# A change to a kernel

A Trainium2 kernel in raw Bass. Each change is traced through the code before it is run; then its result is given, and at the end why.

## The inputs

From the reference program:

~~~python
kernel_name = 'mk_gnn_ffn_d1_gnn_r64_582a8c'
~~~

The reference program's inputs, by name, type and shape:

~~~text
x: float32 [50000, 256]
src: int32 [12500]
dst: int32 [12500]
L0_gnn_W: float32 [512, 256]
L0_gnn_b: float32 [256]
L0_ffn_W_fx: float32 [256, 512]
L0_ffn_b_fx: float32 [512]
L0_ffn_W_x: float32 [256, 512]
L0_ffn_b_x: float32 [512]
L0_ffn_W_slice: float32 [64, 64]
L0_ffn_b_slice: float32 [64]
L0_ffn_W_q: float32 [64, 64]
L0_ffn_W_k: float32 [64, 64]
L0_ffn_W_v: float32 [64, 64]
L0_ffn_W_out: float32 [512, 256]
L0_ffn_b_out: float32 [256]
L0_ffn_temperature: float32 [1, 8, 1, 1]
~~~

## The kernel

This version passes the check below. Parts that the changes do not touch are left out, as marked.

~~~python
from contextlib import ExitStack
import concourse.bass as bass
from concourse import mybir
F32 = mybir.dt.float32
F32R = mybir.dt.float32r
BF16 = mybir.dt.bfloat16
I32 = mybir.dt.int32
ALU = mybir.AluOpType
ACT = mybir.ActivationFunctionType
AX = mybir.AxisListType.X
P = 128
D = 256
NODES = 50000
EDGES = 12500
HEADS, HD, SLICES = 8, 64, 64
HG = HEADS * SLICES
KC = D // P
HC = HG // P
TILES = 4
GROUP = P * TILES
GROUPS = -(-NODES // GROUP)
LAST_ROWS = (NODES - (GROUPS - 1) * GROUP) // TILES
assert (NODES - (GROUPS - 1) * GROUP) % TILES == 0
PAIRS = GROUPS * 2
SLOTS2 = 6
CHUNKS = -(-EDGES // P)
SLOTS = CHUNKS * P
TAIL_EDGES = EDGES - (CHUNKS - 1) * P
NO_NODE = 1 << 17
SKIP = 1 << 20
LN_EPS = 1e-5
NORM_EPS = 1e-12
SCALE = HD ** -0.5
# ... lines 34 to 43 stand in the diff
    for s in range(full * unroll, items + lag):
        step(s // unroll, s % unroll)
def inside(n, total):
    return not isinstance(n, int) or 0 <= n < total
def row(view, n):
    return view[bass.ds(n, 1)].rearrange("a p d -> (a p) d")
def flat(ap):
    return ap.rearrange("p t d -> p (t d)")
def build(nc, x, src, dst, gW, gb, W_fx, b_fx, W_x, b_x, W_slice, b_slice, W_q, W_k, W_v, W_out, b_out,
          temperature, out):
    with ExitStack() as ctx:
        def sb(name, shape, dt=F32, stack=ctx):
            return stack.enter_context(nc.sbuf_tensor(name, shape, dt))
        def sem(name):
            return ctx.enter_context(nc.semaphore(name))
        gated = {nc.gpsimd: sem("pool_gates"), nc.vector: sem("vector_gates"),
                 nc.scalar: sem("scalar_gates")}
        def gate(engine):
            engine.sem_inc(gated[engine], 1)
        ctx.enter_context(nc.allow_non_contiguous_dma("broadcast rows of the small weights"))
        bank = [ctx.enter_context(nc.psum_tensor(f"bank{i}", [P, 512], F32)) for i in range(8)]
        e_src = nc.dram_tensor("e_src", (SLOTS, 1), I32).ap()
        e_dst = nc.dram_tensor("e_dst", (SLOTS + P, 1), I32).ap()
# ... lines 67 to 70 left out
        x_g = x[0:full].rearrange("(g p j) d -> g p (j d)", p=P, j=TILES)
        x_last = x[full:NODES].rearrange("(p j) d -> p (j d)", j=TILES)
        out_g = out[0:full].rearrange("(g p j) d -> g p (j d)", p=P, j=TILES)
        out_last = out[full:NODES].rearrange("(p j) d -> p (j d)", j=TILES)
        nbr_g = nbr.rearrange("(g p j) d -> g p (j d)", p=P, j=TILES)
        x1_g = x1_s.rearrange("(g p j) d -> g p (j d)", p=P, j=TILES)
        ident = sb("ident", [P, P])
        ident_r = sb("ident_r", [P, P], F32R)
        ones_bf = sb("ones_bf", [P, P], BF16)
        W1H = sb("W1H", [P, KC, D], F32R)
        W1L = sb("W1L", [P, KC, D], F32R)
        W2 = sb("W2", [P, KC, D])
        CH = sb("CH", [P, KC, HG], F32R)
        CL = sb("CL", [P, KC, HG], F32R)
        bias_z = sb("bias_z", [P, D], BF16)
        bo_part = sb("bo_part", [P, D])
        WfxA = sb("WfxA", [P, KC, HG])
# ... lines 88 to 90 left out
        wo = sb("wo", [HD, HEADS, D])
        pick_last = sb("pick_last", [P, P])
        last_row = sb("last_row", [P, 1])
        fill = sb("fill", [P, TILES, D])
        minus_half = sb("minus_half", [P, 6])
        with ExitStack() as stage:
            PIECE = SLOTS // 4
            w1 = sb("w1", [P, KC, D], stack=stage)
            wx = sb("wx", [P, KC, HG], stack=stage)
            wxT = sb("wxT", [HD, HEADS, D], stack=stage)
            wxC = sb("wxC", [HD, HEADS, D + 1], stack=stage)
            hot = sb("hot", [1, P], stack=stage)
            ones_f = sb("ones_f", [P, P], stack=stage)
            ws = sb("ws", [HD, SLICES], stack=stage)
            bxT = sb("bxT", [HD, HEADS], stack=stage)
            bs = sb("bs", [P, SLICES], stack=stage)
            tinv = sb("tinv", [P, HEADS], stack=stage)
            tclip = sb("tclip", [P, HEADS], stack=stage)
            c_f = sb("c_f", [P, KC, HG], stack=stage)
            bo_f = sb("bo_f", [P, D], stack=stage)
# ... lines 111 to 113 left out
            wfx_mid = sb("wfx_mid", [P, HG], stack=stage)
            dst_r = sb("dst_r", [CHUNKS, P], I32, stack=stage)
            nxt_r = sb("nxt_r", [CHUNKS, P], I32, stack=stage)
            src_r = sb("src_r", [CHUNKS, P], I32, stack=stage)
# ... lines 118 to 129 left out
            before = sb("before", [P, PIECE], stack=stage)
# ... lines 131 to 136 left out
            small = sem("small_weights_in")
            big = sem("big_weights_in")
            bfx_in = sem("bfx_in")
            edges_in = sem("edges_in")
            filled = sem("pads_filled")
            kept = sem("edges_kept")
            again = sem("sorted_edges_in")
            consts = sem("constants_set")
            selected = sem("constants_selected")
# ... lines 146 to 151 stand in the diff
            fx_sub = sem("wfx_less_middle")
            down_ready = sem("down_ready")
            down_turned = sem("down_turned")
            flag_ready = sem("flag_ready")
            raw_rows = sem("raw_rows")
            raw_turned = sem("raw_turned")
            raw_ready = sem("raw_columns")
            sorted_rows = sem("sorted_rows")
            sorted_turned = sem("sorted_turned")
            order_done = sem("order_done")
# ... lines 162 to 189 left out
            fill_in = sem("fill_in")
            written = [sem(f"fill_written{i}") for i in range(2)]
            fills_done = sem("fills_done")
            bias_ready = sem("bias_z_ready")
# ... lines 194 to 203 left out
            spread = sem("keys_spread")
            masks = sem("masks_ready")
            summed = sem("sums_done")
            total_ready = sem("totals_ready")
# ... lines 208 to 214 left out
            by_chunk = e_dst[0:SLOTS].rearrange("(c i) a -> c (i a)", i=P)
            block = stage.enter_context(nc.Block())
            @block.sync
            def _(sp):
                def edge_rows(tile, source, shift, done):
                    whole = (CHUNKS - 1) * P
                    sp.dma_start(tile[0:CHUNKS - 1, :],
                                 source[shift:whole + shift].rearrange("(c i) -> c i", i=P)).then_inc(done, 16)
                    sp.dma_start(tile[CHUNKS - 1:CHUNKS, 0:TAIL_EDGES - shift],
                                 source[whole + shift:EDGES].rearrange("(c i) -> c i", c=1)).then_inc(done, 16)
                sp.wait_ge(filled, 3)
                edge_rows(dst_r, dst, 0, edges_in)
                edge_rows(nxt_r, dst, 1, edges_in)
                edge_rows(src_r, src, 0, edges_in)
# ... lines 229 to 239 stand in the diff
                        sp.wait_ge(written[j], turn * 16)
                        sp.sem_inc(fills_done, 1)
                    if inside(turn * 2 + j, GROUPS):
                        sp.dma_start(row(nbr_g, turn * 2 + j), flat(fill[:, :, :])).then_inc(written[j], 16)
                run_steps(sp, GROUPS, 2, 2, 1, fill_step)
                for i in range(4):
                    sp.wait_ge(scattered_rows[i], 16 * len(range(i, CHUNKS, 4)))
            @block.scalar
            def _(act):
                for t in range(TILES):
                    act.dma_start(fill[:, t, :], gb.partition_broadcast(P)).then_inc(fill_in, 16)
                act.dma_start(ws[:, :], W_slice).then_inc(small, 16)
                act.dma_start(bxT[:, :], b_x.rearrange("(h d) -> d h", d=HD)).then_inc(small, 16)
                act.dma_start(bs[:, :], b_slice.partition_broadcast(P)).then_inc(small, 16)
                act.dma_start(tinv[:, :], temperature.rearrange("a h b c -> (a h b c)").partition_broadcast(P)).then_inc(small, 16)
                act.dma_start(bo_f[:, :], b_out.partition_broadcast(P)).then_inc(small, 16)
                act.dma_start(WfxA[:, 0, :], W_fx[0:P]).then_inc(small, 16)
                act.dma_start(WfxA[0:P - 1, 1, :], W_fx[P + 1:D]).then_inc(small, 16)
                act.dma_start(WfxA[P - 1:P, 1, :], b_fx.rearrange("(a n) -> a n", a=1)).then_inc(small, 16)
                act.dma_start(wfx_mid[:, :], W_fx[P:P + 1].rearrange("a n -> (a n)").partition_broadcast(P)).then_inc(small, 16)
                act.dma_start(wq[:, :], W_q).then_inc(small, 16)
# ... lines 261 to 271 stand in the diff
                                   ACT.Copy).then_inc(wx_copied, 1)
                def step(turn, j):
                    n = turn * U + j - 5
                    if inside(n, CHUNKS):
                        r, m = (j - 5) % 4, (j - 5) % 2
                        at_least(act, mean_ready, n - 3)
                        act.wait_ge(summed, n + 1)
                        act.activation(total[:, r, :], bank[2 + m][:, 0:D + 2], ACT.Copy).then_inc(total_ready, 1)
# ... lines 280 to 301 left out
                run_steps(act, CHUNKS, 8, U, 2, step)
                act.wait_ge(fx_sub, 2)
                act.dma_start(WfxA[P - 1:P, 1, :], b_fx.rearrange("(a n) -> a n", a=1)).then_inc(bfx_in, 16)
                act.wait_ge(small, 13 * 16)
                act.wait_ge(bfx_in, 16)
            @block.gpsimd
            def _(pool):
                pool.memset(dst_r[:, :], NO_NODE).then_inc(filled, 1)
                pool.memset(nxt_r[:, :], NO_NODE).then_inc(filled, 1)
                pool.memset(src_r[:, :], 0).then_inc(filled, 1)
                pool.memset(ident[:, :], 0.0).then_inc(consts, 1)
# ... lines 313 to 316 left out
                pool.memset(ones_f[:, :], 1.0).then_inc(consts, 1)
                pool.memset(hot[0:1, 0:P - 1], 0.0).then_inc(consts, 1)
                pool.memset(hot[0:1, P - 1:P], 1.0).then_inc(consts, 1)
                pool.wait_ge(consts, 8)
                pool.affine_select(out=ident[:, :], in_=ident[:, :], compare_op=ALU.not_equal, fill=1.0,
                                   base=0, pattern=[[-1, P]], channel_multiplier=1).then_inc(selected, 1)
                pool.affine_select(out=pick_last[:, :], in_=pick_last[:, :], compare_op=ALU.not_equal, fill=1.0,
# ... lines 324 to 333 stand in the diff
                        pool.iota(edge_id[:, q, :], [[P, CHUNKS]], base=-q * PIECE, channel_multiplier=1,
                                  allow_small_or_imprecise_dtypes=True).then_inc(fall_iota, 1)
                    for q in range(4):
                        pool.dma_start(all_i[:, :], e_dst[q * PIECE:(q + 1) * PIECE].rearrange("n a -> (n a)").partition_broadcast(P)).then_inc(all_in, 16)
                        pool.wait_ge(ranked, q + 1)
                    pool.memset(spare[:, 0:1], 0.0).then_inc(chunks_scattered, 1)
                    with pool.Fori(0, CHUNKS) as c:
                        pool.wait_ge(ranked, c + 5)
                        gate(pool)
                        pool.indirect_dma_start(e_dst[0:SLOTS, :], bass.IndirectOffsetOnAxis(ap=rank_i[:, 0:1], axis=0),
                                                moved[:, 0:1], None).then_inc(scattered, 16)
                        pool.indirect_dma_start(e_src, bass.IndirectOffsetOnAxis(ap=rank_i[:, 0:1], axis=0),
                                                moved[:, 1:2], None).then_inc(scattered, 16)
# ... lines 347 to 352 stand in the diff
                def step(turn, j):
                    n = turn * U + j
                    if inside(n, CHUNKS):
                        at_least(pool, xe_ready, n - 7)
                        pool.wait_ge(indexed, n + 1)
# ... lines 358 to 375 left out
                run_steps(pool, CHUNKS, 9, U, 2, step)
            @block.vector
            def _(v):
                done = [0]
                def then(instruction):
                    instruction.then_inc(step, 1)
                    done[0] += 1
                    v.wait_ge(step, done[0])
                def split_bias(b_f, b_rows):
                    then(v.tensor_copy(part[:, 0, :], b_f))
                    then(v.tensor_tensor(rest[:, 0, :], b_f, part[:, 0, :], ALU.subtract))
                    then(v.tensor_copy(part[:, 1, :], rest[:, 0, :]))
                    then(v.tensor_tensor(rest[:, 1, :], rest[:, 0, :], part[:, 1, :], ALU.subtract))
                    then(v.tensor_copy(part[:, 2, :], rest[:, 1, :]))
                    then(v.tensor_scalar(acc[:, 0, :], part[:, 0, :], ident[:, 0:1], None, ALU.mult))
                    then(v.scalar_tensor_tensor(acc[:, 1, :], part[:, 1, :], ident[:, 1:2], acc[:, 0, :],
                                                ALU.mult, ALU.add))
                    return v.scalar_tensor_tensor(b_rows[:, :], part[:, 2, :], ident[:, 2:3], acc[:, 1, :],
                                                  ALU.mult, ALU.add)
                v.wait_ge(edges_in, 6 * 16)
                v.tensor_copy(rows_f[:, 0, :], dst_r[:, :])
                v.tensor_copy(rows_f[:, 1, :], src_r[:, :]).then_inc(raw_rows, 1)
                then(v.tensor_copy(rows_f[:, 2, :], nxt_r[:, :]))
                then(v.tensor_tensor(down[:, :], rows_f[:, 2, :], rows_f[:, 0, :], ALU.is_lt))
                v.reduce_max(down_c[:, :], down[:, :], AX).then_inc(down_ready, 1)
                v.wait_ge(down_turned, 1)
                then(v.reduce_max(flag_f[:, :], bank[7][0:1, 0:CHUNKS], AX))
                v.tensor_copy(flag[:, :], flag_f[:, :]).then_inc(flag_ready, 1)
                v.wait_ge(raw_turned, 1)
                v.tensor_copy(raw[:, 0, :], bank[4][:, 0:CHUNKS]).then_inc(raw_ready, 1)
                then(v.tensor_copy(raw[:, 1, :], bank[4][:, P:P + CHUNKS]))
                v.wait_ge(flag_ready, 1)
                unsorted = v.value_load(flag[0:1, 0:1], min_val=0, max_val=1)
                with v.If(unsorted > 0):
# ... lines 410 to 414 left out
                    with v.Fori(0, CHUNKS) as c:
                        for q in range(4):
                            v.tensor_scalar(place[:, :], before[:, :], edge_id[:, q, bass.ds(c, 1)], -0.5,
                                            ALU.is_lt, ALU.mult).then_inc(counted, 1)
                            v.wait_ge(counted, c * 13 + 3 * q + 1)
                            v.tensor_tensor(place[:, :], place[:, :], all_f[:, q, :], ALU.add).then_inc(counted, 1)
                            v.wait_ge(counted, c * 13 + 3 * q + 2)
                            v.tensor_scalar(place[:, :], place[:, :], raw[:, 0, bass.ds(c, 1)], 0.0,
                                            ALU.is_lt, ALU.add, accum_out=rank4[:, q:q + 1]).then_inc(counted, 1)
                            v.wait_ge(counted, c * 13 + 3 * q + 3)
                        v.reduce_sum(rank_f[:, :], rank4[:, :], AX).then_inc(counted, 1)
                        v.wait_ge(counted, c * 13 + 13)
                        v.wait_ge(chunks_scattered, c + 1)
                        gate(v)
                        v.tensor_copy(moved[:, 0:1], raw[:, 0, bass.ds(c, 1)])
# ... lines 430 to 438 stand in the diff
                v.wait_ge(sorted_turned, 1)
                v.tensor_copy(src_i[:, :], bank[5][:, P:P + CHUNKS])
                v.tensor_copy(keys[:, :, 0], bank[5][:, 0:CHUNKS])
                v.memset(keys[:, 0:1, 1], 0.0)
                v.tensor_copy(key_col[:, :], bank[5][:, 0:CHUNKS])
                v.tensor_scalar(need_f[:, :], bank[7][0:1, P:P + CHUNKS], 1.0 / GROUP, 1.5, ALU.mult, ALU.add)
                then(v.tensor_copy(nxt_c[:, :], bank[5][:, 2 * P:2 * P + CHUNKS]))
                v.tensor_tensor(same[:, :], nxt_c[:, :], key_col[:, :], ALU.is_equal)
                v.tensor_scalar(need_f[:, :], need_f[:, :], float(GROUPS), None, ALU.min)
                then(v.tensor_scalar(keys[:, 1:CHUNKS, 1], key_col[:, 0:CHUNKS - 1], 1.0, last_row[:, 0:1],
                                     ALU.add, ALU.mult))
                v.tensor_copy(need_i[:, :], need_f[:, :])
                v.tensor_scalar(keys[:, :, 1], keys[:, :, 1], -1.0, None, ALU.add)
                then(v.scalar_tensor_tensor(tgt_f[:, :], same[:, :], float(SKIP), key_col[:, :], ALU.mult, ALU.add))
                then(v.tensor_copy(tgt_i[:, :], tgt_f[:, :]))
                def edge_step(turn, j):
# ... lines 455 to 466 left out
                    if inside(n, CHUNKS):
# ... lines 468 to 470 left out
                        v.tensor_tensor(equal[:, q, :, :], bank[m][:, 0:P].unsqueeze(1).to_broadcast([P, 2, P]),
                                        key[:, (j - 3) % 8, :].unsqueeze(2).to_broadcast([P, 2, P]),
                                        ALU.is_equal).then_inc(masks, 1)
# ... lines 474 to 480 left out
                    if inside(n, CHUNKS):
                        r, m = (j - 6) % 4, (j - 6) % 2
                        at_least(v, mean_ready, n - 1)
                        v.wait_ge(total_ready, n + 1)
                        v.reciprocal(r_count[:, m:m + 1], total[:, r, D:D + 1]).then_inc(count_ready, 1)
                    n = turn * U + j - 2
                    if inside(n, CHUNKS):
                        r = (j - 2) % 8
                        v.wait_ge(e_aggr, n + 1)
                        v.tensor_scalar(e_var[:, r:r + 1], e_mv[:, r, 1:2], LN_EPS, None, ALU.add).then_inc(e_eps, 1)
                    n = turn * U + j - 4
                    if inside(n, CHUNKS):
# ... lines 493 to 496 left out
                        v.tensor_scalar(xe[:, r, 0:D], xg[:, r8, :], e_mv[:, r8, 0:1], e_rstd[:, r8:r8 + 1],
                                        ALU.subtract, ALU.mult).then_inc(xe_ready, 1)
                    n = turn * U + j - 8
                    if inside(n, CHUNKS):
                        r = j % 4
                        at_least(v, scattered_rows[r], (turn * 2 + (j - 8) // 4) * 16)
# ... lines 503 to 533 stand in the diff
                pe.wait_ge(raw_rows, 1)
                for i in range(2):
                    last = pe.transpose(bank[4][:, i * P:i * P + CHUNKS], rows_f[:, i, :], ident[0:CHUNKS, 0:CHUNKS])
                last.then_inc(raw_turned, 1)
                pe.wait_ge(down_ready, 1)
                pe.transpose(bank[7][0:1, 0:CHUNKS], down_c[:, :], ident[0:CHUNKS, 0:CHUNKS]).then_inc(down_turned, 1)
                pe.wait_ge(sorted_rows, 1)
                for i in range(3):
                    pe.transpose(bank[5][:, i * P:i * P + CHUNKS], rows_f[:, i, :], ident[0:CHUNKS, 0:CHUNKS])
                pe.transpose(bank[7][0:1, P:P + CHUNKS], rows_f[:, 0, P - 1:P],
                             ident[0:CHUNKS, 0:CHUNKS]).then_inc(sorted_turned, 1)
                pe.wait_ge(big, 3 * 16)
                for h in range(HEADS):
                    for k in range(KC):
                        last = pe.transpose(bank[h // 2][0:HD, (h % 2) * D + k * P:(h % 2) * D + (k + 1) * P],
                                            wx[:, k, h * HD:(h + 1) * HD], ident[:, :])
                    if h % 2:
# ... lines 551 to 557 stand in the diff
                        r, m = (j - 5) % 4, (j - 5) % 2
                        first = isinstance(n, int) and n == 0
                        at_least(pe, total_ready, n)
                        pe.wait_ge(masks, n + 1)
                        pe.wait_ge(xe_ready, n + 1)
                        last = pe.matmul(bank[2 + m][:, 0:D + 2], equal[:, r, 0, :], xe[:, r, :], start=True, stop=first)
# ... lines 564 to 568 left out
                    if inside(n, CHUNKS):
                        pe.wait_ge(indexed, n + 1)
                        at_least(pe, masks, n - 1)
                        pe.matmul(bank[(j - 2) % 2][:, 0:P], key[:, (j - 2) % 8, 0:1].to_broadcast([P, P]), ident[:, :],
                                  start=True, stop=True).then_inc(spread, 1)
                    n = turn * U + j - 7
                    if inside(n, CHUNKS):
# ... lines 576 to 578 left out
                        for k in range(KC):
                            last = pe.transpose(bank[4 + m][:, k * P:(k + 1) * P], mean[:, m, k * P:(k + 1) * P],
                                                ident[:, :])
                        last.then_inc(mean_turned, 1)
                    n = turn * U + j - 8
                    if inside(n, CHUNKS):
                        m = j % 2
                        pe.wait_ge(meanT_ready, n + 1)
                        at_least(pe, product_ready, n - 1)
                        pe.matmul(bank[6 + m][:, 0:D], ones_bf[:, :], bias_z[:, :], start=True, stop=False)
                        for k in range(KC):
# ... lines 590 to 608 stand in the diff
            bn1 = sb("bn1", [P, 2, 2, 6], stack=stage)
            mv1 = sb("mv1", [P, 2, 2, 2], stack=stage)
            xH = sb("xH", [P, 2, 2 * D], F32R, stack=stage)
            xL = sb("xL", [P, 2, 2 * D], F32R, stack=stage)
            xTH = sb("xTH", [P, 2, 2 * D], F32R, stack=stage)
# ... lines 614 to 620 left out
            x1 = sb("x1", [P, 4, TILES, D], stack=stage)
# ... lines 622 to 628 left out
            top = sb("top", [P, 2, 2 * HEADS], stack=stage)
            e = sb("e", [P, 2, 2 * HG], stack=stage)
            esum = sb("esum", [P, 2, 2 * HEADS], stack=stage)
            erec = sb("erec", [P, 2, 2 * HEADS], stack=stage)
# ... lines 633 to 676 left out
            NORM, VAR1, VAR2 = slice(0, 2), slice(2, 4), slice(4, 6)
# ... lines 678 to 681 left out
            def heads(ap):
                return ap.rearrange("p (h g) -> p h g", g=SLICES)
            @block.sync
            def _(sp):
                def step(turn, j):
                    g = turn * U + j
                    if inside(g, GROUPS):
                        r = j % 4
                        at_least(sp, x1_ready, 2 * g - 6)
                        if isinstance(g, int) and g == GROUPS - 1:
                            sp.dma_start(flat(xs[0:LAST_ROWS, r]), x_last).then_inc(x_in[r], 16)
                        else:
                            sp.dma_start(flat(xs[:, r]), row(x_g, g)).then_inc(x_in[r], 16)
                        sp.dma_start(flat(ns[:, r]), row(nbr_g, g)).then_inc(x_in[r], 16)
                    g = turn * U + j - 3
                    if inside(g, GROUPS):
                        r = (j - 3) % 4
                        sp.wait_ge(x1_ready, 2 * g + 2)
                        sp.dma_start(row(x1_g, g), flat(x1[:, r])).then_inc(x1_out[r], 16)
                    for t in range(2):
                        n = (turn * U + j - 5) * 2 + t
                        if inside(n, PAIRS):
                            r = ((j - 5) * 2 + t) % 4
                            sp.wait_ge(wT_ready, 2 * n + 2)
                            sp.dma_start(row(wT_s, n), wT[:, r, :]).then_inc(wT_out[r], 16)
                run_steps(sp, GROUPS, 5, U, 1, step)
                for i in range(4):
                    sp.wait_ge(x1_out[i], 16 * len(range(i, GROUPS, 4)))
                    sp.wait_ge(wT_out[i], 16 * len(range(i, PAIRS, 4)))
            @block.gpsimd
            def _(pool):
# ... lines 713 to 715 left out
                def step(turn, j):
                    n = turn * U + j - 5
                    if inside(n, PAIRS):
                        pool.wait_ge(yH_ready, n + 1)
                        pool.tensor_tensor(yL[:, (j - 5) % 8, :, 0:D], y[:, (j - 5) % 2, :, :],
                                           yH[:, (j - 5) % 8, :, 0:D].bitcast(F32), ALU.subtract).then_inc(yL_ready, 1)
                    n = turn * U + j
                    if inside(n, PAIRS):
# ... lines 724 to 726 left out
                        pool.tensor_tensor(xL[:, r, :], flat(xs[:, gslot, t0:t0 + 2]), xH[:, r, :].bitcast(F32),
                                           ALU.subtract).then_inc(xL_ready, 1)
                    n = turn * U + j - 7
                    if inside(n, PAIRS):
# ... lines 731 to 733 left out
                        pool.tensor_tensor(heads(w[:, r, :]), heads(e[:, r, :]),
                                           erec[:, r, :].unsqueeze(2).to_broadcast([P, 2 * HEADS, SLICES]),
                                           ALU.mult).then_inc(w_ready, 1)
# ... lines 737 to 747 left out
                    if inside(n, PAIRS):
# ... lines 749 to 751 left out
                        pool.tensor_tensor(wL[:, r, :], w[:, r, :], wH[:, r, :].bitcast(F32),
                                           ALU.subtract).then_inc(wL_ready, 1)
                run_steps(pool, PAIRS, LAG, U, 2, step)
            @block.vector
            def _(v):
                v.memset(squares[:, :, :], 1.0).then_inc(squares_set, 1)
                v.wait_ge(squares_set, 1)
                def step(turn, j):
# ... lines 760 to 766 left out
                    if inside(n, PAIRS):
# ... lines 768 to 771 left out
                        for t in range(2):
                            last = v.tensor_scalar(y[:, r, t, :], x1[:, gslot, t0 + t, :], mv2[:, r, t, 0:1],
                                                   roots[:, (j - 1) % 4, 4 + t:5 + t], ALU.subtract, ALU.mult)
                        last.then_inc(y_ready, 1)
                    n = turn * U + j - 2
                    if inside(n, PAIRS):
# ... lines 778 to 782 left out
                        for t in range(2):
                            last = v.scalar_tensor_tensor(z[:, r, t * D:(t + 1) * D], bank[BZ][:, t * D:(t + 1) * D],
                                                          roots[:, (j - 2) % 4, 2 + t:3 + t],
                                                          ns[:, gslot, t0 + t, :], ALU.mult, ALU.add)
                        last.then_inc(z_ready, 1)
                    n = turn * U + j
                    if inside(n, PAIRS):
# ... lines 790 to 801 left out
                        v.tensor_scalar(squares[:, j % 2, VAR1], mv1[:, r, :, 1], LN_EPS, None, ALU.add).then_inc(var1_ready, 1)
                    n = turn * U + j - 7
                    if inside(n, PAIRS):
# ... lines 805 to 809 left out
                        v.reciprocal(erec[:, r, :], esum[:, r, :]).then_inc(erec_ready, 1)
                    n = turn * U + j - 4
                    if inside(n, PAIRS):
# ... lines 813 to 816 left out
                        for t in range(2):
                            last = v.scalar_tensor_tensor(x1[:, gslot, t0 + t, :],
                                                          relu[:, (j - 4) % 4, t * D:(t + 1) * D],
                                                          roots[:, (j - 1) % 4, t:t + 1], xs[:, gslot, t0 + t, :],
                                                          ALU.mult, ALU.add)
# ... lines 822 to 832 left out
                        v.tensor_scalar(squares[:, j % 2, VAR2], mv2[:, r, :, 1], LN_EPS, None, ALU.add).then_inc(var2_ready, 1)
                    n = turn * U + j - 6
                    if inside(n, PAIRS):
                        r = (j - 6) % 2
                        at_least(v, w_ready, n - 1)
                        for t in range(2):
                            v.wait_ge(logits_done, 2 * n + t + 1)
                            v.reduce_max(top[:, r, t * HEADS:(t + 1) * HEADS], heads(bank[BL + t][:, :]),
                                         AX).then_inc(top_ready, 1)
                            v.wait_ge(top_ready, 2 * n + t + 1)
                            v.tensor_tensor(heads(e[:, r, t * HG:(t + 1) * HG]), heads(bank[BL + t][:, :]),
                                            top[:, r, t * HEADS:(t + 1) * HEADS].unsqueeze(2).to_broadcast([P, HEADS, SLICES]),
                                            ALU.subtract).then_inc(shifted, 1)
                run_steps(v, PAIRS, LAG, U, 2, step)
            @block.scalar
            def _(act):
                def step(turn, j):
# ... lines 850 to 908 left out
                run_steps(act, PAIRS, LAG, U, 2, step)
            @block.tensor
            def _(pe):
                pe.wait_ge(ones_y, 3)
                for k in range(KC):
                    pe.matmul(bank[BS + k][:, :], zero_bf[:, 0:P], zero_bf[:, :], start=True, stop=False)
                def turn_parts(high, low):
                    for to, part in ((bank[BTH], high), (bank[BTL], low)):
                        for t in range(2):
                            for k in range(KC):
                                last = pe.transpose(to[:, t * D + k * P:t * D + (k + 1) * P].bitcast(F32R),
                                                    part(t, k), ident_r[:, :])
                    return last
                def step(turn, j):
# ... lines 923 to 930 left out
                    if inside(n, PAIRS):
                        r = (j - 6) % 2
                        pe.wait_ge(yT_ready, n + 1)
                        for t in range(2):
                            at_least(pe, shifted, 2 * n + t - 1)
                            for k in range(KC):
                                at = slice(t * D + k * P, t * D + (k + 1) * P)
                                pe.matmul(bank[BL + t][:, :], yTH[:, r, at], CL[:, k, :], start=(k == 0), stop=False)
                                pe.matmul(bank[BL + t][:, :], yTL[:, r, at], CH[:, k, :], start=False, stop=False)
                                last = pe.matmul(bank[BL + t][:, :], yTH[:, r, at], CH[:, k, :], start=False,
                                                 stop=(k == KC - 1))
                            last.then_inc(logits_done, 1)
                    n = turn * U + j - 1
                    if inside(n, PAIRS):
# ... lines 945 to 947 left out
                        for t in range(2):
                            to = bank[BZ][:, t * D:(t + 1) * D]
                            for k in range(KC):
                                at = slice(t * D + k * P, t * D + (k + 1) * P)
                                pe.matmul(to, xTH[:, r, at], W1L[:, k, :], start=(k == 0), stop=False)
                                pe.matmul(to, xTL[:, r, at], W1H[:, k, :], start=False, stop=False)
                                last = pe.matmul(to, xTH[:, r, at], W1H[:, k, :], start=False, stop=(k == KC - 1))
# ... lines 955 to 963 left out
                    if inside(n, PAIRS):
# ... lines 965 to 967 left out
                        for t in range(2):
                            at_least(pe, wT_ready, 2 * n + t)
                            for k in range(HC):
                                to, at = bank[BW][:, k * P:(k + 1) * P], slice(t * HG + k * P, t * HG + (k + 1) * P)
                                pe.matmul(to, wH[:, r, at], ident_r[:, :], start=True, stop=False)
                                last = pe.matmul(to, wL[:, r, at], ident_r[:, :], start=False, stop=True)
                            last.then_inc(w_turned, 1)
                            all_w = slice(t * HG, (t + 1) * HG)
                            for k in range(KC):
                                at = slice(k * (P + 1), k * (P + 1) + P)
# ... lines 978 to 985 left out
                run_steps(pe, PAIRS, LAG, U, 2, step)
        MH = sb("MH", [P, HC, D], F32R)
        ML = sb("ML", [P, HC, D], F32R)
        with ExitStack() as stage:
            zt = sb("zt", [P, KC, HG], stack=stage)
            norm_b = sb("norm_b", [P, HG], stack=stage)
            norm_r = sb("norm_r", [P, HG], stack=stage)
            ztn = sb("ztn", [P, KC, HG], stack=stage)
# ... lines 994 to 997 left out
            amax = sb("amax", [HD, HEADS], stack=stage)
            att = sb("att", [HD, HG], stack=stage)
            asum = sb("asum", [HD, HEADS], stack=stage)
            arec = sb("arec", [HD, HEADS], stack=stage)
# ... lines 1002 to 1008 left out
            wTg = sb("wTg", [P, SLOTS2, TILES * HG], stack=stage)
            x1g = sb("x1g", [P, SLOTS2, TILES * D], stack=stage)
            wTH = sb("wTH", [P, 2, TILES * HG], F32R, stack=stage)
            wTL = sb("wTL", [P, 2, TILES * HG], F32R, stack=stage)
            res = sb("res", [P, 2, TILES * D], stack=stage)
# ... lines 1014 to 1021 left out
            def hs(h):
                return slice(h * HD, (h + 1) * HD)
            def by_head(ap):
                return ap.rearrange("p (h g) -> p h g", h=HEADS)
            @block.tensor
            def _(pe):
# ... lines 1028 to 1030 left out
                for h in range(HEADS):
                    for k in range(KC):
                        last = pe.matmul(bank[1][0:HD, hs(h)], WfxA[:, k, hs(h)], ztn[:, k, hs(h)],
                                         start=(k == 0), stop=(k == KC - 1))
# ... lines 1035 to 1038 left out
                for h in range(HEADS):
# ... lines 1040 to 1042 left out
                for h in range(HEADS):
# ... lines 1044 to 1046 left out
                for h in range(HEADS):
                    last = pe.transpose(bank[0][0:HD, hs(h)], attn[:, hs(h)], ident[0:HD, 0:HD])
                last.then_inc(tp, 1)
                pe.wait_ge(tv, 15)
                for h in range(HEADS):
# ... lines 1052 to 1054 left out
                for h in range(HEADS):
# ... lines 1056 to 1058 left out
                def step(turn, j):
                    g = turn * SLOTS2 + j
                    if inside(g, GROUPS):
                        r = j % 2
                        pe.wait_ge(low, g + 1)
                        for q in range(2):
                            at_least(pe, added, 2 * g + q - 3)
                            for t in range(2):
                                to = bank[2 * r + q][:, t * D:(t + 1) * D]
                                for k in range(HC):
                                    at = slice(((q * 2 + t) * HC + k) * P, ((q * 2 + t) * HC + k + 1) * P)
# ... lines 1070 to 1074 left out
                run_steps(pe, GROUPS, 0, SLOTS2, 1, step)
            @block.vector
            def _(v):
                done = [0]
                def then(instruction):
                    instruction.then_inc(tv, 1)
                    done[0] += 1
                    v.wait_ge(tv, done[0])
                v.tensor_copy(zt[:, 0, :], bank[6][:, :])
                then(v.tensor_copy(zt[:, 1, :], bank[7][:, :]))
                v.wait_ge(tp, 1)
                then(v.tensor_scalar(norm_b[:, :], bank[0][:, :], 1e-5, None, ALU.add))
                then(v.reciprocal(norm_r[:, :], norm_b[:, :]))
                for k in range(KC):
                    then(v.tensor_tensor(ztn[:, k, :], zt[:, k, :], norm_r[:, :], ALU.mult))
                v.wait_ge(tp, 2)
                then(v.tensor_copy(tokT[:, :], bank[1][0:HD, :]))
                v.wait_ge(tp, 3)
                then(v.tensor_copy(qT[:, :], bank[2][0:HD, :]))
                then(v.tensor_copy(kT[:, :], bank[3][0:HD, :]))
                then(v.tensor_copy(val[:, :], bank[4][0:HD, :]))
                v.wait_ge(tp, 4)
                then(v.reduce_max(amax[:, :], by_head(bank[5][0:HD, :]), AX))
                then(v.tensor_tensor(by_head(att[:, :]), by_head(bank[5][0:HD, :]),
                                     amax[:, :].unsqueeze(2).to_broadcast([HD, HEADS, SLICES]), ALU.subtract))
                v.wait_ge(ta, 1)
                then(v.reduce_sum(asum[:, :], by_head(att[:, :]), AX))
                then(v.reciprocal(arec[:, :], asum[:, :]))
                then(v.tensor_tensor(by_head(attn[:, :]), by_head(att[:, :]),
                                     arec[:, :].unsqueeze(2).to_broadcast([HD, HEADS, SLICES]), ALU.mult))
                v.wait_ge(tp, 5)
                then(v.tensor_copy(attT[:, :], bank[0][0:HD, :]))
                v.wait_ge(tp, 6)
                then(v.tensor_copy(oT[:, :], bank[1][0:HD, :]))
                v.wait_ge(tp, 7)
                for h in range(HEADS):
                    half = slice((h % 2) * HD, (h % 2 + 1) * HD)
                    last = v.tensor_tensor(M[half, h // 2, :], bank[2 + h // 2][half, (h % 2) * D:(h % 2 + 1) * D],
                                           bo_part[half, :], ALU.add)
                then(last)
                then(v.tensor_copy(MH[:, :, :], M[:, :, :]))
                then(v.tensor_tensor(ML[:, :, :], M[:, :, :], MH[:, :, :].bitcast(F32), ALU.subtract))
                def step(turn, j):
                    g = turn * SLOTS2 + j
                    if inside(g, GROUPS):
                        at_least(v, mixed, 2 * g - 2)
                        v.wait_ge(high, g + 1)
                        v.tensor_tensor(wTL[:, j % 2, :], wTg[:, j, :], wTH[:, j % 2, :].bitcast(F32),
                                        ALU.subtract).then_inc(low, 1)
                    g = turn * SLOTS2 + j - 1
                    if inside(g, GROUPS):
                        r, x_slot = (j - 1) % 2, (j - 1) % SLOTS2
                        at_least(v, out_sent[r], (turn * (SLOTS2 // 2) + (j - 1) // 2) * 16)
                        for q in range(2):
                            v.wait_ge(mixed, 2 * g + q + 1)
                            v.tensor_tensor(res[:, r, q * 2 * D:(q + 1) * 2 * D], bank[2 * r + q][:, :],
                                            x1g[:, x_slot, q * 2 * D:(q + 1) * 2 * D], ALU.add).then_inc(added, 1)
                run_steps(v, GROUPS, 1, SLOTS2, 1, step)
            @block.scalar
            def _(act):
                act.wait_ge(tv, 11)
                act.activation(att[:, :], att[:, :], ACT.Exp, scale=SCALE).then_inc(ta, 1)
                def step(turn, j):
# ... lines 1138 to 1144 left out
            def _(sp):
                def step(turn, j):
                    g = turn * SLOTS2 + j
                    if inside(g, GROUPS):
# ... lines 1149 to 1151 left out
                        sp.dma_start(x1g[:, j, :], row(x1_g, g)).then_inc(w_in[j], 16)
                    g = turn * SLOTS2 + j - SLOTS2 + 1
                    if inside(g, GROUPS):
                        r = (j - SLOTS2 + 1) % 2
                        sp.wait_ge(added, 2 * g + 2)
                        if isinstance(g, int) and g == GROUPS - 1:
                            sp.dma_start(out_last, res[0:LAST_ROWS, r, :]).then_inc(out_sent[r], 16)
                        else:
                            sp.dma_start(row(out_g, g), res[:, r, :]).then_inc(out_sent[r], 16)
                run_steps(sp, GROUPS, SLOTS2 - 1, SLOTS2, 1, step)
                for i in range(2):
                    sp.wait_ge(out_sent[i], 16 * (GROUPS // 2))
# ... lines 1164 to 1181 left out
~~~

## The check

Each version is built for the chip and then run in the instruction-level simulator with its race detector on. The run must end, and the outputs must be finite and agree with the reference within bounds. A version can fail by a data race, a semaphore race, a deadlock, NaN or inf, wrong values, a read of memory that it has not written, or a refusal by the build. The simulator fills memory that was never written with NaN and refuses most reads of bytes that still belong to an earlier tile. The race detector takes semaphore waits and drains, with what follows from them, as order. Queue order serves between TensorE's matmuls and transposes, except in the row-tile case below; on another engine it does not order a compute instruction's write after an earlier compute instruction's read, whatever the distance. It also counts as data races, when nothing orders them, two engines on one PSUM bank and 32-partition quadrant, reads included; two matmuls from different row tiles of one tiling mode into one bank and quadrant; and two Pool instructions in which different Q7 cores both read or both write the same 16 partitions, the cores being counted from each operand's start partition. A wait on an engine's compute instruction covers its earlier compute instructions. Most reads of SBUF or PSUM bytes last written under another tensor's name are refused, padding included.

## Change 1, to the kernel above

~~~diff
--- before.py
+++ after.py
@@ -34,10 +34,12 @@
 def at_least(engine, sem, value):
     if not isinstance(value, int) or value > 0:
         engine.wait_ge(sem, value)
-def run_steps(engine, items, lag, unroll, peel, step):
+def run_steps(engine, items, lag, unroll, peel, step, between={}):
     full = items // unroll
     for s in range(peel * unroll):
         step(s // unroll, s % unroll)
+        if s in between:
+            between[s]()
     with engine.Fori(peel, full) as turn:
         for j in range(unroll):
             step(turn, j)
@@ -146,6 +148,7 @@
             wx_turned = sem("wx_turned")
             wx_copied = sem("wx_copied")
             wx_centred = sem("wx_centred")
+            banks_read = sem("c_banks_read")
             c_done = sem("c_done")
             c_scaled = sem("c_scaled")
             step = sem("vector_step")
@@ -229,11 +232,6 @@
                 sp.dma_start(wx[:, :, :], W_x.rearrange("(k p) n -> p k n", p=P)).then_inc(big, 16)
                 sp.dma_start(w1[:, :, :], gW[0:D].rearrange("(k p) n -> p k n", p=P)).then_inc(big, 16)
                 sp.dma_start(W2[:, :, :], gW[D:2 * D].rearrange("(k p) n -> p k n", p=P)).then_inc(big, 16)
-                sp.wait_ge(edges_in, 6 * 16)
-                sp.dma_start(by_chunk, dst_r[:, :]).then_inc(kept, 16)
-                sp.dma_start(e_src.rearrange("(c i) a -> c (i a)", i=P), src_r[:, :]).then_inc(kept, 16)
-                sp.dma_start(e_dst[SLOTS:SLOTS + P - TAIL_EDGES].rearrange("(c i) a -> c (i a)", c=1),
-                             dst_r[CHUNKS - 1:CHUNKS, TAIL_EDGES:P]).then_inc(kept, 16)
                 sp.wait_ge(fill_in, TILES * 16)
                 def fill_step(turn, j):
                     if inside(turn * 2 + j - 2, GROUPS):
@@ -261,11 +259,6 @@
                 act.dma_start(wk[:, :], W_k).then_inc(small, 16)
                 act.dma_start(wv[:, :], W_v).then_inc(small, 16)
                 act.dma_start(wo[:, :, :], W_out.rearrange("(h d) n -> d h n", d=HD)).then_inc(small, 16)
-                act.wait_ge(order_done, 1)
-                act.wait_ge(raw_ready, 1)
-                act.dma_start(dst_r[:, :], by_chunk).then_inc(again, 16)
-                act.dma_start(nxt_r[:, :], e_dst[1:SLOTS + 1].rearrange("(c i) a -> c (i a)", i=P)).then_inc(again, 16)
-                act.dma_start(src_r[:, :], e_src.rearrange("(c i) a -> c (i a)", i=P)).then_inc(again, 16)
                 for q in range(4):
                     act.wait_ge(wx_turned, q + 1)
                     act.activation(wxT[:, 2 * q:2 * q + 2, :].rearrange("d h c -> d (h c)"), bank[q][0:HD, :],
@@ -324,10 +317,14 @@
                                    base=1 - P, pattern=[[0, P]], channel_multiplier=1).then_inc(selected, 1)
                 pool.affine_select(out=last_row[:, :], in_=last_row[:, :], compare_op=ALU.not_equal, fill=1.0,
                                    base=1 - P, pattern=[[0, 1]], channel_multiplier=1).then_inc(selected, 1)
-                pool.wait_ge(kept, 3 * 16)
                 pool.wait_ge(flag_ready, 1)
                 unsorted = pool.value_load(flag[0:1, 0:1], min_val=0, max_val=1)
                 with pool.If(unsorted > 0):
+                    pool.dma_start(by_chunk, dst_r[:, :]).then_inc(kept, 16)
+                    pool.dma_start(e_src.rearrange("(c i) a -> c (i a)", i=P), src_r[:, :]).then_inc(kept, 16)
+                    pool.dma_start(e_dst[SLOTS:SLOTS + P - TAIL_EDGES].rearrange("(c i) a -> c (i a)", c=1),
+                                 dst_r[CHUNKS - 1:CHUNKS, TAIL_EDGES:P]).then_inc(kept, 16)
+                    pool.wait_ge(kept, 3 * 16)
                     pool.iota(before[:, :], [[1, PIECE]], base=0, channel_multiplier=0,
                               allow_small_or_imprecise_dtypes=True).then_inc(fall_iota, 1)
                     for q in range(4):
@@ -347,6 +344,11 @@
                         pool.wait_ge(scattered, c * 32 + 32)
                         gate(pool)
                         pool.memset(spare[:, 0:1], 0.0).then_inc(chunks_scattered, 1)
+                    pool.wait_ge(raw_ready, 1)
+                    pool.dma_start(dst_r[:, :], by_chunk).then_inc(again, 16)
+                    pool.dma_start(nxt_r[:, :], e_dst[1:SLOTS + 1].rearrange("(c i) a -> c (i a)", i=P)).then_inc(again, 16)
+                    pool.dma_start(src_r[:, :], e_src.rearrange("(c i) a -> c (i a)", i=P)).then_inc(again, 16)
+                    pool.wait_ge(again, 3 * 16)
                 pool.memset(spare[:, 1:2], 0.0).then_inc(order_done, 1)
                 pool.memset(xe[:, :, D:D + 1], 1.0).then_inc(ones_set, 1)
                 pool.memset(xe[:, :, D + 1:D + 2], 0.0).then_inc(ones_set, 1)
@@ -430,9 +432,7 @@
                         v.tensor_copy(moved[:, 1:2], raw[:, 1, bass.ds(c, 1)])
                         v.tensor_copy(rank_i[:, :], rank_f[:, :]).then_inc(ranked, 1)
                 v.wait_ge(selected, 3)
-                v.wait_ge(fill_in, TILES * 16)
-                split_bias(fill[:, 0, :], bias_z).then_inc(bias_ready, 1)
-                v.wait_ge(again, 3 * 16)
+                v.wait_ge(order_done, 1)
                 v.tensor_copy(rows_f[:, 0, :], dst_r[:, :])
                 v.tensor_copy(rows_f[:, 1, :], src_r[:, :])
                 v.tensor_copy(rows_f[:, 2, :], nxt_r[:, :]).then_inc(sorted_rows, 1)
@@ -503,31 +503,41 @@
                         gate(v)
                         v.tensor_copy(need[:, r:r + 1], need_i[:, bass.ds(n, 1)])
                         v.tensor_copy(s_idx[:, r:r + 1], tgt_i[:, bass.ds(n, 1)]).then_inc(targeted, 1)
-                run_steps(v, CHUNKS, 8, U, 2, edge_step)
-                v.wait_ge(small, 13 * 16)
-                v.tensor_copy(ident_r[:, :], ident[:, :])
-                then(v.tensor_scalar(tclip[:, :], tinv[:, :], 0.1, 5.0, ALU.max, ALU.min))
-                then(v.reciprocal(tinv[:, :], tclip[:, :]))
-                over_slices = tinv[:, :].unsqueeze(2).to_broadcast([P, HEADS, SLICES])
-                v.wait_ge(wx_copied, 4)
-                v.tensor_copy(wxC[:, :, D], bxT[:, :])
-                v.tensor_tensor(wxC[:, :, 0:D], wxT[:, :, :], wxT[:, :, P:P + 1].to_broadcast([HD, HEADS, D]),
-                                ALU.subtract).then_inc(wx_centred, 1)
-                v.wait_ge(c_done, 1)
-                for k in range(KC):
-                    then(v.tensor_tensor(c_f[:, k, :].rearrange("p (h g) -> p h g", h=HEADS),
-                                         bank[k][:, :].rearrange("p (h g) -> p h g", h=HEADS), over_slices, ALU.mult))
-                v.wait_ge(big, 3 * 16)
-                for k in range(KC):
-                    then(v.scalar_tensor_tensor(w1[:, k, :], bank[3][:, 0:D], -1.0 / D, w1[:, k, :],
-                                                ALU.mult, ALU.add))
-                v.tensor_copy(W1H[:, :, :], w1[:, :, :])
-                then(v.tensor_copy(CH[:, :, :], c_f[:, :, :]))
-                v.tensor_tensor(W1L[:, :, :], w1[:, :, :], W1H[:, :, :].bitcast(F32), ALU.subtract)
-                v.tensor_tensor(CL[:, :, :], c_f[:, :, :], CH[:, :, :].bitcast(F32), ALU.subtract)
-                v.tensor_scalar(bo_part[:, :], bo_f[:, :], 1.0 / HEADS, None, ALU.mult)
-                for k in range(KC):
-                    v.tensor_tensor(WfxA[:, k, :], WfxA[:, k, :], wfx_mid[:, :], ALU.subtract).then_inc(fx_sub, 1)
+                def part_bias():
+                    v.wait_ge(fill_in, TILES * 16)
+                    split_bias(fill[:, 0, :], bias_z).then_inc(bias_ready, 1)
+                def part_centre():
+                    v.wait_ge(small, 13 * 16)
+                    v.wait_ge(wx_copied, 4)
+                    v.tensor_copy(wxC[:, :, D], bxT[:, :])
+                    v.tensor_tensor(wxC[:, :, 0:D], wxT[:, :, :], wxT[:, :, P:P + 1].to_broadcast([HD, HEADS, D]),
+                                    ALU.subtract).then_inc(wx_centred, 1)
+                    v.tensor_scalar(bo_part[:, :], bo_f[:, :], 1.0 / HEADS, None, ALU.mult)
+                    then(v.tensor_scalar(tclip[:, :], tinv[:, :], 0.1, 5.0, ALU.max, ALU.min))
+                    then(v.reciprocal(tinv[:, :], tclip[:, :]))
+                def part_scale():
+                    v.wait_ge(c_done, 1)
+                    for k in range(KC):
+                        v.tensor_tensor(c_f[:, k, :].rearrange("p (h g) -> p h g", h=HEADS),
+                                        bank[4 + k][:, :].rearrange("p (h g) -> p h g", h=HEADS),
+                                        tinv[:, :].unsqueeze(2).to_broadcast([P, HEADS, SLICES]), ALU.mult)
+                    for k in range(KC):
+                        last = v.scalar_tensor_tensor(w1[:, k, :], bank[6][:, 0:D], -1.0 / D, w1[:, k, :],
+                                                      ALU.mult, ALU.add)
+                    then(last)
+                    v.sem_inc(banks_read, 1)
+                def part_high():
+                    v.tensor_copy(ident_r[:, :], ident[:, :])
+                    v.tensor_copy(W1H[:, :, :], w1[:, :, :])
+                    then(v.tensor_copy(CH[:, :, :], c_f[:, :, :]))
+                def part_low():
+                    v.tensor_tensor(W1L[:, :, :], w1[:, :, :], W1H[:, :, :].bitcast(F32), ALU.subtract)
+                    v.tensor_tensor(CL[:, :, :], c_f[:, :, :], CH[:, :, :].bitcast(F32), ALU.subtract)
+                def part_fx():
+                    for k in range(KC):
+                        v.tensor_tensor(WfxA[:, k, :], WfxA[:, k, :], wfx_mid[:, :], ALU.subtract).then_inc(fx_sub, 1)
+                run_steps(v, CHUNKS, 8, U, 2, edge_step, {3: part_centre, 5: part_bias, 6: part_scale, 9: part_high,
+                                                          11: part_low, 13: part_fx})
             @block.tensor
             def _(pe):
                 pe.wait_ge(selected, 3)
@@ -551,7 +561,6 @@
                         last.then_inc(wx_turned, 1)
                 pe.wait_ge(wx_copied, 4)
                 pe.wait_ge(ones_set, 2)
-                pe.wait_ge(bias_ready, 1)
                 def step(turn, j):
                     n = turn * U + j - 5
                     if inside(n, CHUNKS):
@@ -590,19 +599,21 @@
                             last = pe.matmul(bank[6 + m][:, 0:D], meanT[:, m, k * P:(k + 1) * P], W2[:, k, :],
                                              start=False, stop=(k == KC - 1))
                         last.then_inc(multiplied, 1)
-                run_steps(pe, CHUNKS, 8, U, 2, step)
-                pe.wait_ge(masks, CHUNKS)
-                pe.wait_ge(total_ready, CHUNKS)
-                pe.wait_ge(small, 13 * 16)
-                pe.wait_ge(wx_centred, 1)
-                for k in range(KC):
-                    last = pe.matmul(bank[3][:, 0:D], ones_f[:, :], w1[:, k, :], start=(k == 0), stop=(k == KC - 1))
-                for h in range(HEADS):
-                    cols = slice(h * SLICES, (h + 1) * SLICES)
-                    pe.matmul(bank[0][:, cols], wxC[:, h, 0:P], ws[:, :], start=True, stop=True)
-                    pe.matmul(bank[1][:, cols], wxC[:, h, P + 1:D + 1], ws[:, :], start=True, stop=False)
-                    last = pe.matmul(bank[1][:, cols], hot[0:1, :], bs[0:1, :], start=False, stop=True)
-                last.then_inc(c_done, 1)
+                def part_c():
+                    pe.wait_ge(wx_centred, 1)
+                    pe.wait_ge(small, 13 * 16)
+                    for k in range(KC):
+                        pe.matmul(bank[6][:, 0:D], ones_f[:, :], w1[:, k, :], start=(k == 0), stop=(k == KC - 1))
+                    for h in range(HEADS):
+                        cols = slice(h * SLICES, (h + 1) * SLICES)
+                        pe.matmul(bank[4][:, cols], wxC[:, h, 0:P], ws[:, :], start=True, stop=True)
+                        pe.matmul(bank[5][:, cols], wxC[:, h, P + 1:D + 1], ws[:, :], start=True, stop=False)
+                        last = pe.matmul(bank[5][:, cols], hot[0:1, :], bs[0:1, :], start=False, stop=True)
+                    last.then_inc(c_done, 1)
+                def part_free():
+                    pe.wait_ge(banks_read, 1)
+                    pe.wait_ge(bias_ready, 1)
+                run_steps(pe, CHUNKS, 8, U, 2, step, {4: part_c, 6: part_free})
         with ExitStack() as stage:
             xs = sb("xs", [P, 4, TILES, D], stack=stage)
             ns = sb("ns", [P, 4, TILES, D], stack=stage)
~~~

### Trace

1. The hunks in order.
 - `run_steps` gains `between={}`, called after peeled step s.
 - New semaphore `banks_read`.
 - Sync loses the wait on `edges_in` and the three `kept` stores.
 - Scalar loses its waits on `order_done` and `raw_ready` and the three `again` loads into `dst_r`, `nxt_r`, `src_r`.
 - Pool issues the stores and reloads inside `If(unsorted > 0)`.
 - Vector drops the early `split_bias`, and waits `order_done` 1 instead of `again` 48.
 - The vector tail becomes `part_*` functions run after peeled steps 3, 5, 6, 9, 11, 13.
 - PE drops the `bias_ready` wait before the loop; its tail becomes `part_c` after step 4 (banks 4, 5, 6) and `part_free` after step 6.

2. Peel is 2 and U is presumably 8 (slots `% 8`, `j % 4`, and `(turn * 2 + (j - 8) // 4)`), giving 16 peeled steps. The keys 3 to 13 and 4, 6 lie below 16, so each part runs once. Even with U = 8, CHUNKS = ceil(12500/128) = 98, full = 12. Other callers take the empty default, which is never mutated.

3. Unsorted path. Pool waits `flag_ready`, incremented by a vector copy that follows `v.wait_ge(edges_in, 6 * 16)`. Does that cover Pool reading `dst_r` in the stores? Vector waited for 96, then its later instruction raised `flag_ready`, so the loads precede. `src_r` belongs to the same six DMAs. The `kept` wait of 48 precedes `e_dst` reads. The scatters wait `scattered` c*32+32 each trip, so the last trip leaves all landed before the reload.

4. Reload overwrites `dst_r`, `nxt_r`, `src_r`. Earlier readers are the vector copies into `rows_f`. The first two end in `raw_rows`, the third in `then`, which vector waits. `flag_ready` comes after those waits in vector, and a wait on an engine's compute instruction covers its earlier compute instructions. The DMA stores that read `dst_r` finished by `kept` 48. `nxt_r` is filled from `e_dst[1:SLOTS+1]`: index SLOTS is written by the third store, 84 elements from SLOTS (128 − 84 = 44, as TAIL_EDGES = 12500 − 97*128 = 84, so 44 elements), which includes SLOTS. Good.

5. Sorted path. `e_dst`, `e_src` are not written; are they read elsewhere? In the printed lines only inside the If. In the sorted case `dst_r` keeps NO_NODE pads and `nxt_r` has dst shifted by one, with its last column: `tile[0:97]` takes source[1:12417], whose row c column 127 is dst[128c+128], right. The tail row has 83 entries, then NO_NODE; pad entry 83 is NO_NODE, equal to what `e_dst` index gave. Previously column 127 of the last row came from index SLOTS = NO_NODE too. Values agree.

6. `rows_f` overwrite on vector: `v.tensor_copy(rows_f[:, 0, :], dst_r[:, :])` after `order_done`. Earlier readers of `rows_f` 0 and 1 are PE transposes signalled by `raw_turned`, which vector has waited. `rows_f` 2 and 0 were read by the `is_lt` inside `then`. In the sorted case, is vector ordered after the loads? It waited `edges_in` itself. In the unsorted case Pool waits `again` 48 and then memsets `spare[:, 1:2]` with `order_done`. Closed.

   Does the previous scalar wait on `raw_ready` guard anything lost? `raw_ready` is set by vector after `raw_turned`; Pool's wait inside the If stands in for it. Vector itself passes `raw_turned` in both branches.

7. Bank 4 holds raw transposes, bank 5 sorted ones, bank 7 the flags. Vector reads bank 5 in `key_col`, `nxt_c` before the edge loop. When does PE first write bank 4 again? Raw part 1 was copied with `then`. PE's `part_c` waits `wx_centred`, raised in vector after step 3, so all those reads precede. Bank 6 was not used earlier.

8. The weight path: wxT transposes to banks 0 to 3; scalar copies, `wx_copied` 4 before PE's loop. Scalar no longer waits `order_done` before these; does it need anything from it? It waits `wx_turned`. PE waits `sorted_turned`-era work by queue order, and `big` itself. No cycle: PE's transposes need `sorted_rows`, from vector after `order_done`, from Pool, which needs only `flag_ready` (and `ranked`, `raw_ready` in the branch).

9. PE steps and `part_c`. Bank users: spread banks 0, 1 at n = s−2; sums banks 2, 3 at n = s−5; mean transposes banks 4, 5 at n = s−7; products banks 6, 7 at n = s−8. First write of bank 4 is at step 7, bank 6 at step 8. `part_c` after step 4 and `part_free` after step 6 therefore enclose the borrowed use: `banks_read` is waited before step 7. Is `sem_inc(banks_read, 1)` a completion signal? `then(last)` first waits `step` on the vector's last read, covering the earlier ones. So the increment follows completion.

10. Deadlock test. Vector after step 3 waits `small` 208 and `wx_copied` 4. Scalar's `wx_copied` comes before its loop; `small` counts DMAs: four in scalar's first, ws,bxT,bs,tinv,bo_f (5), WfxA three (8), wfx_mid (9), wq, wk, wv, wo (13). 13*16 = 208, all issued before. PE after step 4 waits `wx_centred`; for PE steps 0 to 4 it needs `indexed` from vector or elsewhere and `masks` n−1 for n up to 2, so mask 1, needing vector's mask n = 0 (step 3, slot `(j - 3) % 8`) at step 3, before `part_centre`. Good. Vector steps 4, 5, 6 need: mask n = 1, 2, 3 from spread n+1 ≤ 4, issued by PE at step s = n+2 ≤ 5 or, for mask at vector step 6 (n = 3), spread 4 at PE step 5. PE step 5 lies after `part_c`, which waits vector's part after step 3 and `small`. Vector step 6 may need `total_ready` 1 (n = j−6 = 0): scalar needs `summed` 1 from PE step 5, which needs `masks` 1 and `xe_ready` 1 (vector step 4). Fine. `part_scale` after vector step 6 waits `c_done` from PE step 4.

11. PE step 6 needs `masks` 2, `xe_ready` 2 (vector step 5), spread 4 needing masks 3 (vector step 5). Then `part_free` waits `banks_read`, vector step 6, and `bias_ready`, vector step 5. Vector step 7 onward needs spread 5 (PE step 7) for mask n = 4; spread 5 (n = 4) is PE step 6. No cycle. Vector's wait at step 6 for `summed`-side n = 1 does not arise. `mean_ready` n−1 is ≤ 0 there.

12. Scalar during the peel. `part_centre` depends on nothing in its loop. After the loop, scalar waits `fx_sub` 2, then overwrites `WfxA` row 127 with b_fx. `fx_sub` now fires at step 13, earlier than before. Closed. Vector's `split_bias` uses `part`, `rest`, `acc`: are these aliases with loop buffers? Their declarations are left out; all names differ from the printed loop buffers. `ident` is ready by `selected` 3, and `part_bias` runs after. Sync's fill stores only read `fill`.

13. Vector hazards inside parts. `wxC` read by PE after `wx_centred`, attached to the second vector instruction, covering the first. `bo_part` read long after. `tclip`→`tinv` use `then`. In `part_scale` two `c_f` writes and w1 in-place updates: PE reads of w1 for bank 6 are before `c_done` in order. Is `c_done`, on the last matmul, covering the bank 6 matmuls? A wait on an engine's compute instruction covers its earlier compute instructions. `then(last)` covers `c_f` and w1 before `part_high`.

14. `part_low` reads `W1H`, `CH`: `then(CH copy)` covers W1H. `part_fx` in place on `WfxA`; `small` was waited. The `step` semaphore counts by `done`; does another use intervene in `edge_step`? `then` inside `edge_step` in a loop could not keep counts, and none is printed. Name shadowing: vector's `step` is the semaphore and its loop function is `edge_step`; PE defines its own local `step` and never uses the semaphore. In PE `part_c` the dropped `last =` is rebound later.

15. Accumulation groups in bank 5: `wxC` (start) then `hot` (stop) complete per column slice before the next start; the first_mm of the next slice clears bits, not data, as the Trainium skill on PSUM states. Bank 4 starts and stops alone. `hot` is [1,128] against K = 1, `wxC` K = 64 rows, `ones_f` K = 128. Do different row tiles meet in one bank? K = 64 and K = 1 both start at partition 0, and this same sequence ran in banks 0 and 1 before; tiling positions share row 0. Bank 4/5/6 PE writes versus vector: vector's bank reads 4 to 6 follow `c_done`; PE's steps 5 and 6 touch banks 0 to 3. Scalar reads banks 2, 3 only.

16. Then later PE writes: bank 6 matmul at step 8 has `bias_z`, needing `bias_ready` before step 7. Closed. Vector's mid-peel reads of bank 7 flags were before the loop, and product bank 7 at step 9 follows.

17. End of block: removed waits. PE's final `wait_ge(masks, CHUNKS)` and `total_ready` protected banks 0 to 3 before the old tail; now nothing follows but the block end. DMA `kept` and `again` are both waited inside the branch; `bfx_in` at scalar's end. Sync formerly waited nothing on `kept`. PE's W1H, CH readers are in the next block after the barrier.

18. Pool DMA legality: `by_chunk` from `dst_r` is I32 to I32, contiguous rows of 128; SWDGE may do it. Pool reading `dst_r` was memset by itself earlier, `filled` having been waited by sync before the loads. The `again` semaphore in the sorted branch stays 0 and no one waits for it outside the If. `kept` is likewise used only there; lines 410-414 of vector's branch are left out and might wait on them, but they run only when Pool's branch does. Does Pool's `all_i` read begin after `kept`? Yes. Vector's wait `ranked` chain needs Pool iota first, unchanged.

19. Weighing. No fault was met. The riskiest new access is vector and PE sharing banks 4 to 6 in the peel, closed by `pe.wait_ge(banks_read, 1)` after step 6, ahead of the mean transposes at step 7. What stays unproved is hidden lines of `edge_step` and of scalar. The forecast is a pass.

Verdict before the run: it passes the check (chance of passing: 80 in 100).

### Result

The version passed the check.

## Why change 1 passed

A near version failed with a data race:

~~~text
PsumBankConflict: PSUM bank conflict (core 0): PE WRITE(bank0) and the earlier DVE READ(bank0) both use PSUM bank 0, partitions 0-31, and nothing orders them: the earlier instruction is DVE instruction #56 and engine PE is only synchronized with DVE instructions through #52.
Prior Instruction I-1401 : DVE TensorTensor wait:S[keys_spread]>=3 out=[dt.float32@equal_set+512:[[1024, 128], [1, 256]]] in=[dt.float32@bank0_set:[[512, 128], [0, 2], [1, 128]], dt.float32@key_set+4:[[16, 128], [1, 2], [0, 128]]] op=AluOpType.is_equal  update:S[masks_ready]++1
[cut]
~~~

From that version to this one:

~~~diff
--- before.py
+++ after.py
@@ -149,4 +149,5 @@
             wx_copied = sem("wx_copied")
             wx_centred = sem("wx_centred")
+            banks_read = sem("c_banks_read")
             c_done = sem("c_done")
             c_scaled = sem("c_scaled")
@@ -518,13 +519,12 @@
                     v.wait_ge(c_done, 1)
                     for k in range(KC):
-                        for q in range(2):
-                            heads4 = slice(q * (HEADS // 2), (q + 1) * (HEADS // 2))
-                            v.tensor_tensor(c_f[:, k, q * D:(q + 1) * D].rearrange("p (h g) -> p h g", g=SLICES),
-                                            bank[4 + 2 * k + q][:, D:2 * D].rearrange("p (h g) -> p h g", g=SLICES),
-                                            tinv[:, heads4].unsqueeze(2).to_broadcast([P, HEADS // 2, SLICES]), ALU.mult)
+                        v.tensor_tensor(c_f[:, k, :].rearrange("p (h g) -> p h g", h=HEADS),
+                                        bank[4 + k][:, :].rearrange("p (h g) -> p h g", h=HEADS),
+                                        tinv[:, :].unsqueeze(2).to_broadcast([P, HEADS, SLICES]), ALU.mult)
                     for k in range(KC):
-                        last = v.scalar_tensor_tensor(w1[:, k, :], bank[0][:, D:2 * D], -1.0 / D, w1[:, k, :],
+                        last = v.scalar_tensor_tensor(w1[:, k, :], bank[6][:, 0:D], -1.0 / D, w1[:, k, :],
                                                       ALU.mult, ALU.add)
                     then(last)
+                    v.sem_inc(banks_read, 1)
                 def part_high():
                     v.tensor_copy(ident_r[:, :], ident[:, :])
@@ -537,6 +537,6 @@
                     for k in range(KC):
                         v.tensor_tensor(WfxA[:, k, :], WfxA[:, k, :], wfx_mid[:, :], ALU.subtract).then_inc(fx_sub, 1)
-                run_steps(v, CHUNKS, 8, U, 2, edge_step, {3: part_centre, 5: part_bias, 8: part_scale, 10: part_high,
-                                                          12: part_low, 14: part_fx})
+                run_steps(v, CHUNKS, 8, U, 2, edge_step, {3: part_centre, 5: part_bias, 6: part_scale, 9: part_high,
+                                                          11: part_low, 13: part_fx})
             @block.tensor
             def _(pe):
@@ -604,13 +604,15 @@
                     pe.wait_ge(small, 13 * 16)
                     for k in range(KC):
-                        pe.matmul(bank[0][:, D:2 * D], ones_f[:, :], w1[:, k, :], start=(k == 0), stop=(k == KC - 1))
+                        pe.matmul(bank[6][:, 0:D], ones_f[:, :], w1[:, k, :], start=(k == 0), stop=(k == KC - 1))
                     for h in range(HEADS):
-                        cols = slice(D + (h % 4) * SLICES, D + (h % 4 + 1) * SLICES)
-                        pe.matmul(bank[4 + h // 4][:, cols], wxC[:, h, 0:P], ws[:, :], start=True, stop=True)
-                        pe.matmul(bank[6 + h // 4][:, cols], wxC[:, h, P + 1:D + 1], ws[:, :], start=True, stop=False)
-                        last = pe.matmul(bank[6 + h // 4][:, cols], hot[0:1, :], bs[0:1, :], start=False, stop=True)
+                        cols = slice(h * SLICES, (h + 1) * SLICES)
+                        pe.matmul(bank[4][:, cols], wxC[:, h, 0:P], ws[:, :], start=True, stop=True)
+                        pe.matmul(bank[5][:, cols], wxC[:, h, P + 1:D + 1], ws[:, :], start=True, stop=False)
+                        last = pe.matmul(bank[5][:, cols], hot[0:1, :], bs[0:1, :], start=False, stop=True)
                     last.then_inc(c_done, 1)
+                def part_free():
+                    pe.wait_ge(banks_read, 1)
                     pe.wait_ge(bias_ready, 1)
-                run_steps(pe, CHUNKS, 8, U, 2, step, {5: part_c})
+                run_steps(pe, CHUNKS, 8, U, 2, step, {4: part_c, 6: part_free})
         with ExitStack() as stage:
             xs = sb("xs", [P, 4, TILES, D], stack=stage)
~~~

The easiest place to break is the borrowing of PSUM banks for the weight products while the edge loop is already running. Spreads use banks 0 and 1, sums 2 and 3, mean transposes first write bank 4 at step 7, and bias products first write bank 6 at step 8. `part_c`, after PE step 4, writes only banks 4, 5 and 6. `pe.wait_ge(wx_centred, 1)` puts it after vector's earlier reads of banks 4 and 5. `part_free`, after step 6, holds PE until vector has read the results: `then(last)` waits for the last read, then `v.sem_inc(banks_read, 1)` follows.

The near version put the column sums in `bank[0][:, D:2 * D]` after step 5. Vector's mask with `wait:S[keys_spread]>=3` was reading bank 0 for n = 2. PE's spread for n = 3 had waited only for two masks, and `wx_centred` comes from vector step 3. Other columns do not help: the message and the PSUM page both count a conflict by bank and 32-partition quadrant.

The near version also read banks 4 to 7 after vector step 8 with no printed wait holding PE's step 7 and 8 writes; likely a second conflict, not run. What the chip does with the passing version is not settled by this run.

The trace in hindsight. The forecast was right. Step 9 decided it: the bank timetable plus `banks_read` after `then(last)`; step 15 added that steps 5 and 6 touch banks 0 to 3.

False: step 4, "84 elements from SLOTS": the third store moves 128 − 84 = 44, as its own clause then says. Step 10, "four in scalar's first": scalar's first four loads raise `fill_in`, not `small`; the thirteen on `small` are the ones listed after them. Step 11, "spread 5 (PE step 7)": the fifth spread is n = 4 at PE step 6, as it then says. Step 15, "Scalar reads banks 2, 3 only": printed code also reads `bank[q]` for q 0 to 3 before the loop, closed by `pe.wait_ge(wx_copied, 4)`.

Step 2 guessed U = 8; step 12 and step 14 rested partly on left-out lines, as did scalar's loop reads. The pass settles these doubts for the simulator.

To carry over. When work is moved into a running pipeline and borrows PSUM, list which step first and last uses each whole bank, not its columns, and find the wait that orders the borrower after the last earlier reader and the next user after the borrower's reader.
